# A change to a kernel

A Trainium2 kernel in raw Bass. Each change is traced through the code before it is run; then its result is given, and at the end why.

## The inputs

From the reference program:

~~~python
kernel_name = 'mk_metaformer_d2_conv_nchw128_r4_430bcb'
~~~

The reference program's inputs, by name, type and shape:

~~~text
x: float32 [8, 32, 16, 16]
L0_conv_freq_weights: float32 [32]
L0_conv_wq: float32 [32, 32]
L0_conv_bq: float32 [32]
L0_conv_wk: float32 [32, 32]
L0_conv_bk: float32 [32]
L0_conv_wv: float32 [32, 32]
L0_conv_bv: float32 [32]
L0_conv_wo: float32 [32, 32]
L0_conv_bo: float32 [32]
L0_ffn_ffn_w1: float32 [33, 19, 32, 128]
L0_ffn_ffn_b1: float32 [33, 19, 128]
L0_ffn_ffn_w2: float32 [33, 19, 128, 32]
L0_ffn_ffn_b2: float32 [33, 19, 32]
L0_ffn_wq: float32 [33, 19, 32, 32]
L0_ffn_wk: float32 [33, 19, 32, 32]
L0_ffn_wv: float32 [33, 19, 32, 32]
L0_ffn_wo: float32 [33, 19, 32, 32]
L0_ffn_attn_mask: bool [33, 19]
L0_ffn_ffn_mask: bool [33, 19]
L1_conv_w_off: float32 [54, 32, 3, 3]
L1_conv_b_off: float32 [54]
L1_conv_w: float32 [32, 32, 3, 3]
L1_conv_b: float32 [32]
L1_conv_gamma: float32 [32]
L1_conv_beta: float32 [32]
L1_ffn_gate_w: float32 [16, 32]
L1_ffn_gate_b: float32 [16]
L1_ffn_weight1: float32 [16, 33, 128]
L1_ffn_weight2: float32 [16, 129, 32]
~~~

## The kernel

This version passes the check below. Parts that the changes do not touch are left out, as marked.

~~~python
import concourse.bass as bass
from concourse import mybir
from contextlib import ExitStack
import numpy as np
B, C, H, W = 8, 32, 16, 16
N = H * W
P = 128
BP = P // C
J = B // BP
F = J * N
NH = N // P
STEPS, OPS = 33, 19
HID = 128
DG, K = 2, 3
TAPS = K * K
CG = C // DG
GK = DG * TAPS
OCH = 3 * GK
E, TOPK = 16, 8
QSCALE = float(C) ** -0.5
NEST = (3, 3, 2)
assert 2 * NEST[0] * NEST[1] * NEST[2] >= STEPS + 1
NONE = 4 * STEPS
TPAD = 32
OMBANK = (4, 7)
WROWS = 8
NWIN = 4
BLK = 64
FIRST, REST = slice(0, 1), slice(1, F)
FILL = (6, 4)
OPAD = 64
XROWS = H + 4
# ... lines 33 to 36 left out
ALU = mybir.AluOpType
ACT = mybir.ActivationFunctionType
AX = mybir.AxisListType
# ... lines 40 to 62 left out
def step_codes():
    return np.broadcast_to(4 * np.arange(STEPS)[None, :] - NONE, (OPS, STEPS)).astype(np.float32)
class Chain:
    def __init__(self, eng, sem):
        self.eng, self.sem, self.n = eng, sem, 0
# ... lines 68 to 71 left out
def metaformer_kernel(nc, a, out):
    _, CA = constants()
    NCST = max(e for _, e in CA.values())
    ctx = ExitStack()
    def sb(name, shape, dt=f32):
        return ctx.enter_context(nc.sbuf_tensor(name, shape, dt))
    sems = {}
    def sem(name):
        if name not in sems:
            sems[name] = ctx.enter_context(nc.semaphore(name))
        return sems[name]
    with ctx:
        cst = sb("cst", [P, NCST])
        def const(name):
            return cst[:, CA[name][0]:CA[name][1]]
        ident, meanm, fold = const("ident"), const("mean"), const("fold")
# ... lines 88 to 96 left out
        a4t = sb("a4t", [P, 4, P])
        r4 = sb("r4", [P, 4, P])
        acol = sb("acol", [P, 4])
        bqs = sb("bqs", [P, 1])
        bvrow = sb("bvrow", [P, C])
        q_sb = sb("q_sb", [P, BP, F])
        k_sb = sb("k_sb", [P, F])
        v_sb = sb("v_sb", [P, J * NH, P])
        negmax = sb("negmax", [P, B, NH])
        rowsum = sb("rowsum", [P, B, NH])
        rinv = sb("rinv", [P, B, NH])
        att = sb("att", [P, F])
# ... lines 109 to 123 left out
        woff = sb("woff", [P, K, OPAD])
        omc = sb("omc", [P, J, F])
        wc = sb("wc", [P, TAPS, BP, C])
# ... lines 127 to 141 left out
        smat = sb("smat", [P, 3, K3 * BP, P])
        smatT = sb("smatT", [P, 2, K3, BP, P])
        early = smat[:, :, :, :].rearrange("p r u n -> p (r u n)")
        probs = early[:, 0:2 * F].rearrange("p (r h m) -> p r h m", r=2, h=NH)
        probsT = early[:, 2 * F:4 * F].rearrange("p (r h m) -> p r h m", r=2, h=NH)
        relu = smatT[:, :, :, :, :].rearrange("p r k g n -> p (r k g n)")[:, 0:BP * F].rearrange(
            "p (g n) -> p g n", g=BP)
        samp = sb("samp", [P, 2, K3, P])
# ... lines 150 to 153 left out
        gw_n = sb("gw_n", [E, C])
        gwt = sb("gwt", [P, J, BP, J, E])
# ... lines 156 to 173 left out
        fin = sb("fin", [P, F])
        ps = ctx.enter_context(nc.psum_tensor("ps", [P, 8, 512], f32))
        LOOP = ["l_col", "l_done", "l_first", "l_hcol", "l_z_act", "l_z_dve", "l_hid", "l_relu_act", "l_relu_dve", "l_ffn", "l_h"]
        ATT = ["w", "proj", "q", "q1", "k", "v", "sc", "mx", "ex", "nrm", "pt", "pts", "av", "att", "wo", "fin", "dchain",
               "achain"]
        for n in LOOP:
            sem(n)
        for n in ATT:
            sem("r_" + n)
        loop_sems = range(sem(LOOP[0]).num, sem("r_" + ATT[-1]).num + 1)
# ... lines 184 to 193 left out
        def dr(name):
            return a[name]
        def every_pair(ap):
            return ap.unsqueeze(0).broadcast_to([BP, *ap.shape])
        def att_pe(pe, px, weights, between=None):
            S = lambda n: sem(px + n)
            wq_, wk_, wv_, wo_ = weights
            nc.tensor.matmul(ps[:, 0, :], wq_, u[:, :], start=True, stop=True).then_inc(S("proj"), 1)
            nc.tensor.matmul(ps[:, 1, :], wk_, u[:, :], start=True, stop=True).then_inc(S("proj"), 1)
            for i in range(J * NH):
                last = nc.tensor.matmul(ps[:, 2, i * P:(i + 1) * P], u[:, i * P:(i + 1) * P], wv_,
                                        start=True, stop=True)
            last.then_inc(S("proj"), 1)
            def scores(t):
                bp, j = t % BP, t // BP
                if t >= 2:
                    pe.wait_ge(S("ex"), 2 * (t - 1))
                pe.wait_ge(S("q1") if j else S("q"), bp + 1)
                pe.wait_ge(S("k"), j + 1)
                for h in range(NH):
                    q0 = j * N + h * P
                    last = nc.tensor.matmul(ps[:, 3 + t % 2, h * N:(h + 1) * N], q_sb[:, bp, q0:q0 + P],
                                            k_sb[:, j * N:(j + 1) * N], start=True, stop=True)
                last.then_inc(S("sc"), 1)
            def transposes(t):
                pe.wait_ge(S("nrm"), t + 1)
                if t >= 2:
                    pe.wait_ge(S("pts"), t - 1)
                for mh in range(NH):
                    for h in range(NH):
                        last = nc.tensor.transpose(ps[:, 5 + t % 2, mh * N + h * P:mh * N + (h + 1) * P],
                                                   probs[:, t % 2, h, mh * P:(mh + 1) * P], ident)
                last.then_inc(S("pt"), 1)
            def values(t):
                bp, j = t % BP, t // BP
                pe.wait_ge(S("pts"), t + 1)
                if t == 0:
                    pe.wait_ge(S("v"), 1)
                for mh in range(NH):
                    last = nc.tensor.matmul(ps[C * bp:C * bp + C, 7, j * N:(j + 1) * N],
                                            v_sb[:, j * NH + mh, C * bp:C * bp + C], probsT[:, t % 2, mh, :],
                                            start=(mh == 0), stop=(mh == NH - 1))
                last.then_inc(S("av"), 1)
            scores(0)
            scores(1)
            for t in range(B + 1):
                if between and t == BP - 1:
                    pe.wait_ge(S("q1"), BP)
                    between()
                if t + 2 < B:
                    scores(t + 2)
                if t == B - 1:
                    keep_clock(3, 3)
                if t < B:
                    transposes(t)
                else:
                    keep_clock(2, 3)
                if t >= 1:
                    values(t - 1)
            keep_clock(2, 3)
            pe.wait_ge(S("att"), 1)
            if between:
                pe.wait_ge(sem("c_wa"), BP + K)
            nc.tensor.matmul(ps[:, 0, :], wo_, att[:, :], start=True, stop=True).then_inc(S("wo"), 1)
            keep_clock(3, 7)
        def att_act(act, px, bq, bk, between=None):
            S = lambda n: sem(px + n)
            act.wait_ge(S("proj"), 2)
            for j in range(J):
                nc.scalar.activation(k_sb[:, j * N:j * N + N], ps[:, 1, j * N:j * N + N], ACT.Identity,
                                     bias=bk).then_inc(S("k"), 1)
            for t in range(B):
                if t < BP:
                    rows = slice(C * t, C * t + C)
                    act.wait_ge(S("q"), t + 1)
                    nc.scalar.activation(q_sb[rows, t, N:], ps[rows, 0, N:], ACT.Identity, scale=QSCALE,
                                         bias=bq if isinstance(bq, float) else bq[rows, :]).then_inc(S("q1"), 1)
                act.wait_ge(S("mx"), t + 1)
                if t >= 2:
                    act.wait_ge(S("pt"), t - 1)
                for h in range(NH):
                    nc.scalar.activation(probs[:, t % 2, h, :], ps[:, 3 + t % 2, h * N:(h + 1) * N], ACT.Exp,
                                         bias=negmax[:, t, h:h + 1],
                                         accum_out=rowsum[:, t, h:h + 1]).then_inc(S("ex"), 1)
                if t >= 1:
                    copy_probs(act, S, t - 1)
                if between:
                    between(t)
            copy_probs(act, S, B - 1)
        def copy_probs(act, S, t):
            act.wait_ge(S("pt"), t + 1)
            if t >= 2:
                act.wait_ge(S("av"), t - 1)
            nc.scalar.activation(probsT[:, t % 2, :, :], ps[:, 5 + t % 2, :], ACT.Copy).then_inc(S("pts"), 1)
        def table_step(link, t):
            am, fm_ = masks[:, 0, :], masks[:, 1, :]
            t0, t1 = table[:, 0, :], table[:, 1, :]
            if t == 0:
                link.eng.wait_ge(sem("ld_m"), 48)
                link(nc.vector.memset(table[:, :, STEPS:], 0.0))
                link(nc.vector.tensor_tensor(t1[:, 0:STEPS], am, fm_, ALU.max))
                link(nc.vector.scalar_tensor_tensor(out=t0[:, 0:STEPS], in0=am, scalar=2.0, in1=codes[:, :],
                                                    op0=ALU.mult, op1=ALU.add))
            elif t == 1:
                link(nc.vector.tensor_tensor(t0[:, 0:STEPS], t0[:, 0:STEPS], fm_, ALU.add))
                link(nc.vector.tensor_tensor(t0[:, 0:STEPS], t0[:, 0:STEPS], t1[:, 0:STEPS], ALU.mult))
            elif t < 5:
                for n in (2 * (t - 2), 2 * (t - 2) + 1):
                    d, (src_, dst) = 1 << n, ((t0, t1) if n % 2 == 0 else (t1, t0))
                    link(nc.vector.tensor_tensor(dst[:, 0:STEPS], src_[:, 0:STEPS], src_[:, d:d + STEPS], ALU.min))
            elif t == 5:
                nc.vector.tensor_scalar(nexts_op[:, :], t0[:, 0:STEPS + 1], float(NONE), None,
                                        ALU.add).then_inc(sem("table_op"), 1)
        def att_dve(dve, px, bq, bv, between=None):
            S = lambda n: sem(px + n)
            link = Chain(dve, S("dchain"))
            dve.wait_ge(sem("ld_cst"), 16)
            dve.wait_ge(S("proj"), 1)
            for g in range(BP):
                rows = slice(C * g, C * g + C)
                nc.vector.tensor_scalar(q_sb[rows, g, 0:N], ps[rows, 0, 0:N], bq[rows, :], QSCALE,
                                        ALU.add, ALU.mult).then_inc(S("q"), 1)
            dve.wait_ge(S("proj"), 3)
            if bv is None:
                nc.vector.tensor_copy(v_sb[:, :, :], ps[:, 2, :]).then_inc(S("v"), 1)
            else:
                nc.vector.tensor_tensor(v_sb[:, :, :].rearrange("p i (g c) -> p (i g) c", c=C),
                                        ps[:, 2, :].rearrange("p (i c) -> p i c", c=C),
                                        bv.unsqueeze(1).broadcast_to([P, J * NH * BP, C]),
                                        ALU.add).then_inc(S("v"), 1)
            def maxima(t):
                dve.wait_ge(S("sc"), t + 1)
                nc.vector.tensor_reduce(negmax[:, t, :], ps[:, 3 + t % 2, :].rearrange("p (h m) -> p h m", h=NH),
                                        AX.X, ALU.max, negate=True).then_inc(S("mx"), 1)
            maxima(0)
            maxima(1)
            for t in range(B):
                dve.wait_ge(S("ex"), 2 * (t + 1))
                link(nc.vector.reciprocal(rinv[:, t, :], rowsum[:, t, :]))
                for h in range(NH):
                    ins = nc.vector.tensor_scalar(probs[:, t % 2, h, :], probs[:, t % 2, h, :],
                                                  rinv[:, t, h:h + 1], None, ALU.mult)
                ins.then_inc(S("nrm"), 1)
                if t + 2 < B:
                    maxima(t + 2)
                if between:
                    between(link, t)
            dve.wait_ge(S("av"), B)
            nc.vector.tensor_copy(att[:, :], ps[:, 7, :]).then_inc(S("att"), 1)
            dve.wait_ge(S("wo"), 1)
        def keep_clock(n, bank, weights=ident, data=cst[:, 0:N]):
            for _ in range(n):
                nc.tensor.matmul(ps[:, bank, 0:N], weights, data, start=True, stop=True)
        def norm_pe(pe, i, bank, fills=(4, 4)):
            nc.tensor.matmul(ps[:, 5, :], meanm, x[:, :], start=True, stop=True).then_inc(sem("norm_mean"), 1)
            keep_clock(fills[0], bank)
            pe.wait_ge(sem("norm_sq"), i)
            nc.tensor.matmul(ps[:, 6, :], meanm, sq[:, :], start=True, stop=True).then_inc(sem("norm_var"), 1)
            keep_clock(fills[1], bank)
        def norm_act(act, i, eps):
            if i != 3:
                act.wait_ge(sem("norm_xc"), i)
                nc.scalar.activation(sq[:, :], xc[:, :], ACT.Square).then_inc(sem("norm_sq"), 1)
            act.wait_ge(sem("norm_var"), i)
            nc.scalar.activation(rstd[:, :], ps[:, 6, :], ACT.Ln, bias=eps).then_inc(sem("norm_ln"), 1)
            act.wait_ge(sem("norm_ln"), i)
            nc.scalar.activation(rstd[:, :], rstd[:, :], ACT.Exp, scale=-0.5).then_inc(sem("norm_rstd"), 1)
# ... lines 361 to 363 left out
        def norm_dve(dve, i):
            deviations(dve, i)
            dve.wait_ge(sem("norm_rstd"), i)
        def recurrent(eng, body):
            cur = eng.alloc_register("cur")
            op = eng.alloc_register("op")
            code = eng.alloc_register("code")
            at = eng.alloc_register("at")
            wi = eng.alloc_register("wi")
            has_att = eng.alloc_register("has_att")
            has_ffn = eng.alloc_register("has_ffn")
            eng.reg_mov(cur, 0)
            with eng.Fori(0, NEST[0]), eng.If_cmp(cur, STEPS + 1, "IS_LT"), \
                    eng.Fori(0, NEST[1]), eng.If_cmp(cur, STEPS + 1, "IS_LT"), eng.Fori(0, NEST[2]):
                for p in range(2):
                    with eng.If_cmp(cur, STEPS + 1, "IS_LT"):
                        body.start(eng)
                        eng.load(op, topi[0:1, 0:1])
                        eng.reg_mul(at, op, STEPS + 1)
                        eng.reg_add(at, at, cur)
                        ati = eng.snap(at, min_val=0, max_val=OPS * (STEPS + 1) - 1)
                        eng.load(code, nexts[0:1, bass.ds(ati, 1)])
                        eng.reg_alu(cur, code, 2, ALU.logical_shift_right)
                        eng.reg_mul(wi, cur, OPS)
                        eng.reg_add(wi, wi, op)
                        eng.reg_add(cur, cur, 1)
                        eng.reg_alu(has_ffn, code, 1, ALU.bitwise_and)
                        eng.reg_alu(has_att, code, 2, ALU.bitwise_and)
                        with eng.If_cmp(code, NONE, "IS_LT"):
                            body.begin(eng)
                            with eng.If_cmp(has_att, 0, "IS_NE"):
                                body.attention(eng, wi, p)
                            with eng.If_cmp(has_ffn, 0, "IS_NE"):
                                body.ffn(eng, wi, p)
                            with eng.If_cmp(has_ffn, 0, "IS_EQ"):
                                body.no_ffn(eng, p)
                        with eng.If_cmp(code, NONE, "IS_GE"):
                            body.finish(eng)
# ... lines 402 to 409 left out
            def begin(self, sp):
                pass
            def attention(self, sp, wi, p):
                i = sp.snap(wi, min_val=0, max_val=STEPS * OPS - 1)
                w4 = dr("L0_ffn_w4")[bass.ds(i, 1), :, :].rearrange("o c d -> (o c) d")
                sp.dma_start(rs4[:, :, :].rearrange("p a c -> p (a c)"), every_pair(w4)).then_inc(
                    sem("l_attn_w_%d" % p), 16)
            def ffn(self, sp, wi, p):
                i = sp.snap(wi, min_val=0, max_val=STEPS * OPS - 1)
                step = lambda name: dr("L0_ffn_ffn_" + name)[bass.ds(i, 1)]
                l_w2 = sem("l_w2_%d" % p)
                sp.dma_start(w1[:, p, :], every_pair(step("w1").rearrange("o c d -> (o c) d"))).then_inc(
                    sem("l_w1_%d" % p), 16)
                sp.dma_start(w2b1[:, p, :], step("w2b1").rearrange("o c d -> (o c) d")).then_inc(l_w2, 16)
                sp.dma_start(b2[:, p:p + 1], every_pair(step("b2").rearrange("o (c k) -> (o c) k", k=1))).then_inc(l_w2, 16)
            def no_ffn(self, sp, p):
                pass
            def finish(self, sp):
                pass
        class PEBody:
# ... lines 430 to 433 left out
            def begin(self, pe):
                pe.wait_ge(sem("clear_pe"), 1)
                pe.sem_clear(sem("clear_pe"))
            def attention(self, pe, wi, p):
                keep_clock(4, 7)
                pe.wait_ge(sem("r_w"), 1)
                att_pe(pe, "r_", [r4[:, n, :] for n in range(4)])
                pe.wait_ge(sem("r_fin"), 1)
            def ffn(self, pe, wi, p):
                keep_clock(FILL[p], 7)
                w2 = w2b1[:, p, 0:C]
                pe.wait_ge(sem("l_z_act"), 2)
                pe.wait_ge(sem("l_z_dve"), 2)
                def hidden(g):
                    rows = slice(2 * C * (g // 2), 2 * C * (g // 2) + 2 * C)
                    nc.tensor.matmul(ps[:, g, :], w1z[rows, g % 2, :], u[rows, :],
                                     start=True, stop=True).then_inc(sem("l_hid"), 1)
                hidden(0)
                hidden(1)
                pe.wait_ge(sem("l_w2_%d" % p), 32)
                pe.wait_ge(sem("l_relu_act"), 1)
                nc.tensor.matmul(ps[0:C, 6, 0:1], w2, relu[:, 0, 0:1], start=True, stop=True).then_inc(sem("l_first"), 1)
                hidden(2)
                pe.wait_ge(sem("l_hcol"), 1)
                nc.tensor.matmul(ps[0:1, 5, 0:C], hcol[:, :], ident[0:C, 0:C],
                                 start=True, stop=True).then_inc(sem("l_col"), 1)
                hidden(3)
                for g in range(BP):
                    pe.wait_ge(sem("l_relu_dve" if g % 2 else "l_relu_act"), g // 2 + 1)
                    last = nc.tensor.matmul(ps[C * g:C * g + C, 4, :], w2, relu[:, g, :],
                                            start=True, stop=True)
                last.then_inc(sem("l_ffn"), 1)
            def no_ffn(self, pe, p):
                nc.tensor.matmul(ps[0:1, 5, 0:C], u[0:C, 0:1], ident[0:C, 0:C],
                                 start=True, stop=True).then_inc(sem("l_col"), 1)
            def finish(self, pe):
                pe.wait_ge(sem("b_x"), 1)
                norm_pe(pe, 3, 7, (2, 2))
        class ACTBody:
# ... lines 473 to 475 left out
            def begin(self, act):
                pass
            def attention(self, act, wi, p):
                att_act(act, "r_", 0.0, 0.0)
            def ffn(self, act, wi, p):
                act.wait_ge(sem("zero_r4"), 2)
                act.wait_ge(sem("l_w1_%d" % p), 16)
                spread_w1(lambda o, i: nc.scalar.activation(o, i, ACT.Copy), 0, p, "l_z_act")
                act.wait_ge(sem("l_w2_%d" % p), 32)
                for g in (0, 2):
                    act.wait_ge(sem("l_hid"), g + 1)
                    nc.scalar.activation(relu[:, g, :], ps[:, g, :], ACT.Relu,
                                         bias=w2b1[:, p, C:C + 1]).then_inc(sem("l_relu_act"), 1)
                act.sem_inc(sem("l_done"), 1)
            def no_ffn(self, act, p):
                act.sem_inc(sem("l_done"), 1)
            def finish(self, act):
                pass
        class DVEBody:
            def start(self, dve):
                pass
            def begin(self, dve):
                pass
            def attention(self, dve, wi, p):
                dve.wait_ge(sem("l_attn_w_%d" % p), 16)
                dve.wait_ge(sem("zero_r4"), 1)
                for g in range(BP):
                    rows = slice(C * g, C * g + C)
                    last = nc.vector.tensor_copy(r4[rows, :, rows], rs4[rows, :, :])
                last.then_inc(sem("r_w"), 1)
                att_dve(dve, "r_", zero, None)
                nc.vector.tensor_copy(u[:, :], ps[:, 0, :]).then_inc(sem("r_fin"), 1)
                dve.wait_ge(sem("r_fin"), 1)
            def ffn(self, dve, wi, p):
                dve.wait_ge(sem("zero_r4"), 2)
                dve.wait_ge(sem("l_w1_%d" % p), 16)
                spread_w1(nc.vector.tensor_copy, 1, p, "l_z_dve")
                dve.wait_ge(sem("l_w2_%d" % p), 32)
                def hidden(g):
                    dve.wait_ge(sem("l_hid"), g + 1)
                    nc.vector.tensor_scalar(relu[:, g, :], ps[:, g, :], w2b1[:, p, C:C + 1], 0.0,
                                            ALU.add, ALU.max).then_inc(sem("l_relu_dve"), 1)
                hidden(1)
                dve.wait_ge(sem("l_first"), 1)
                nc.vector.tensor_scalar(hcol[:, :], ps[0:C, 6, 0:1], b2[0:C, p:p + 1], None,
                                        ALU.add).then_inc(sem("l_hcol"), 1)
                self.pick(dve)
                hidden(3)
                dve.wait_ge(sem("l_ffn"), 1)
                nc.vector.tensor_scalar(u[:, :], ps[:, 4, :], b2[:, p:p + 1], None, ALU.add).then_inc(sem("l_h"), 1)
                dve.wait_ge(sem("l_h"), 1)
                self.end(dve, p)
# ... lines 528 to 545 left out
        def pick_op(dve, name):
            link = Chain(dve, sem(name))
            link(nc.vector.max(top[:, :], ps[0:1, 5, 0:OPS]))
            link(nc.vector.max_index(topi[:, :], top[:, :], ps[0:1, 5, 0:OPS]))
            dve.sem_inc(sem("go_pe"), 1)
            dve.sem_inc(sem("go_sp"), 1)
# ... lines 552 to 554 left out
        def by_act(bp, k):
            return (bp * K + k) % 2 == 0
        def copies(j, eng):
            return (j + 1) * sum(by_act(g, k) == (eng == 0) for g in range(BP) for k in range(K))
# ... lines 559 to 573 left out
        def on_pool(n):
            return n % 4 == 3
# ... lines 576 to 593 left out
        def y_count(nw, jh, w):
            return jh * nw + w + nw - 1
# ... lines 596 to 712 left out
            def transposes(n):
                if on_pool(n):
                    pe.wait_ge(sem("s_wp"), n // 4 + 1)
                else:
                    pe.wait_ge(sem("s_wd"), n - (n + 1) // 4 + 1)
                if n >= 2:
                    pe.wait_ge(sem("s_smt"), n - 1)
                for kk in range(K3):
                    for bp in range(BP):
                        last = nc.tensor.transpose(ps[:, 3 * (n % 2) + kk, bp * P:(bp + 1) * P],
                                                   smat[:, n % 3, kk * BP + bp, :], ident)
                last.then_inc(sem("s_tr"), 1)
# ... lines 725 to 768 left out
        def _(sp):
            sp.dma_start(x[:, :], dr("x")).then_inc(sem("ld_x"), 16)
            sp.dma_start(cst[:, :], dr("cst")).then_inc(sem("ld_cst"), 16)
            sp.dma_start(a4[:, :, :], every_pair(dr("L0_conv_w4"))).then_inc(sem("ld_a"), 16)
            sp.dma_start(acol[:, :], every_pair(dr("L0_conv_col"))).then_inc(sem("ld_a"), 16)
            sp.dma_start(bvrow[:, :], dr("L0_conv_bv").partition_broadcast(P)).then_inc(sem("ld_a"), 16)
            sp.dma_start(masks[:, 0, :], dr("L0_ffn_attn_mask")).then_inc(sem("ld_m"), 16)
            sp.dma_start(masks[:, 1, :], dr("L0_ffn_ffn_mask")).then_inc(sem("ld_m"), 16)
            sp.dma_start(codes[:, :], dr("codes")).then_inc(sem("ld_m"), 16)
            sp.wait_ge(sem("table_op"), 1)
            sp.dma_start(nexts[0:1, :].rearrange("a (o s) -> a o s", o=OPS), nexts_op[:, :]).then_inc(sem("table"), 16)
            sp.wait_ge(sem("table"), 16)
            recurrent(sp, SPBody())
            for j in range(J):
                half = slice(j * N, j * N + N)
                sp.wait_ge(sem("out_ready"), j + 1)
                sp.dma_start(out[:, half], fin[:, half]).then_inc(sem("stored"), 16)
            sp.wait_ge(sem("stored"), 16 * J)
        @block.gpsimd
        def _(pool):
            nc.gpsimd.memset(a4t[:, :, :], 0.0).then_inc(sem("zero_a4"), 1)
            nc.gpsimd.memset(q_sb[:, :, :], 0.0).then_inc(sem("zero_a4"), 1)
            nc.gpsimd.memset(r4[:, :, :], 0.0).then_inc(sem("zero_r4"), 1)
            nc.gpsimd.memset(w1z[:, :, :], 0.0).then_inc(sem("zero_r4"), 1)
            pool.dma_start(woff_n[:, :], dr("L1_conv_w_off").rearrange("o c a b -> o (c a b)")).then_inc(sem("ld_c"), 16)
            pool.dma_start(wc_n[:, :], dr("L1_conv_w").rearrange("o c a b -> o (c a b)")).then_inc(sem("ld_c"), 16)
            pool.dma_start(gw_n[:, :], dr("L1_ffn_gate_w")).then_inc(sem("ld_c"), 16)
            pool.dma_start(boff[:, :], dr("L1_conv_b_off").partition_broadcast(P)).then_inc(sem("ld_c"), 16)
            nc.gpsimd.memset(xwin[:, :, :, :], 0.0).then_inc(sem("zero_c"), 1)
            nc.gpsimd.memset(woff[:, :, :], 0.0).then_inc(sem("zero_c"), 1)
            nc.gpsimd.memset(wc[:, :, :, :], 0.0).then_inc(sem("zero_c"), 1)
            nc.gpsimd.memset(gwt[:, :, :, :, :], 0.0).then_inc(sem("zero_c"), 1)
            nc.gpsimd.memset(xs[:, :, :, :, :], 0.0).then_inc(sem("zero_c"), 1)
            nc.gpsimd.memset(xt[:, :, :, :, :, :], 0.0).then_inc(sem("zero_c"), 1)
            pool.wait_ge(sem("zero_c"), 6)
            nc.gpsimd.memset(pooled[C:C + 1, :, :], 1.0).then_inc(sem("zero_c"), 1)
            pool.dma_start(ccol[:, :], every_pair(dr("L1_conv_col"))).then_inc(sem("ld_d"), 16)
            pool.dma_start(gb[:, :], dr("L1_ffn_gate_b").rearrange("(e k) -> e k", k=1).unsqueeze(0).broadcast_to(
                [B, E, 1])).then_inc(sem("ld_d"), 16)
            pool.dma_start(ew1[:, :, :], dr("L1_ffn_weight1").rearrange("e d h -> d e h")).then_inc(sem("ld_d"), 16)
            w2_ = dr("L1_ffn_weight2").rearrange("e h o -> h e o")
            pool.dma_start(ew2[:, :, :], w2_[0:HID, :, :]).then_inc(sem("ld_d"), 16)
            pool.dma_start(eb2[:, :], dr("L1_ffn_weight2")[:, HID, :].unsqueeze(0).broadcast_to(
                [B, E, C])).then_inc(sem("ld_d"), 16)
            by_fit(pool, lambda wins: sample_pool(pool, wins))
        @block.scalar
        def _(act):
            nc.scalar.preload_act_table_set("natural_log_exp_and_others")
            act.wait_ge(sem("ld_cst"), 16)
            norm_act(act, 1, eps6)
            def weights_of_3(t):
                if t == BP:
                    act.wait_ge(sem("c_w"), 1)
                    act.wait_ge(sem("zero_c"), 7)
                if t >= BP:
                    g = t - BP
                    rows = slice(C * g, C * g + C)
                    if g < K:
                        taps = ps[0:C, 0, 0:TAPS * OCH].rearrange("c (i k o) -> c k i o", k=K, o=OCH)
                        nc.scalar.activation(woff[rows, :, 0:OCH], taps[:, g, :, :], ACT.Copy).then_inc(sem("c_wa"), 1)
                    nc.scalar.activation(wc[rows, :, g, :], ps[0:C, 1, 0:TAPS * C].rearrange("c (t o) -> c t o", o=C),
                                         ACT.Copy).then_inc(sem("c_wa"), 1)
            act.wait_ge(sem("a_bqs"), 1)
            att_act(act, "a_", bqs, acol[:, 2:3], weights_of_3)
            norm_act(act, 2, eps5)
            act.wait_ge(sem("table"), 16)
            recurrent(act, ACTBody())
            norm_act(act, 3, eps6)
            for j in range(J):
                act.wait_ge(sem("c_u"), j + 1)
                spread(lambda o, i: nc.scalar.activation(o, i, ACT.Copy), j, 0, "c_xsa")
            def channels_first(j):
                act.wait_ge(sem("c_omc"), j + 1)
                nc.scalar.activation(omc[:, j, :], ps[:, j, :], ACT.Copy).then_inc(sem("c_omcs"), 1)
            def exp_mask(j):
                act.wait_ge(sem("c_oms"), j + 1)
                i = slice(NH * BP * j, NH * BP * j + NH * BP)
                nc.scalar.activation(msk[:, i, :], om[:, i, 2 * GK:], ACT.Exp, scale=-1.0).then_inc(sem("c_me"), 1)
            channels_first(0)
            exp_mask(0)
            channels_first(1)
            tent_y(act, 0)
            tent_x(act, 0)
            exp_mask(1)
            windows(lambda o, i: nc.scalar.activation(o, i, ACT.Copy), act, "c_xt", NWIN, "c_xts")
            def run(wins):
                if len(wins) > 1:
                    windows(lambda o, i: nc.scalar.activation(o, i, ACT.Copy), act, "s_xt", 2, "s_xts")
                sample_act(act, wins)
            by_fit(act, run)
            act.wait_ge(sem("c_var"), 1)
            link = Chain(act, sem("a_main"))
            link(nc.scalar.activation(bn[:, 2:3], ps[:, 1, 0:1], ACT.Ln, bias=eps5))
            nc.scalar.activation(bn[:, 3:4], bn[:, 2:3], ACT.Exp, scale=-0.5).then_inc(sem("c_rs"), 1)
            norm_act(act, 4, eps5)
            act.wait_ge(sem("e_ut"), 1)
            nc.scalar.activation(ut[:, :, :].rearrange("p i c -> p (i c)"), ps[:, 1, :], ACT.Copy).then_inc(sem("e_uts"), 1)
            act.wait_ge(sem("e_max"), 1)
            nc.scalar.activation(pr[:, :], lg[:, :], ACT.Exp, bias=lnm[:, 0:1], accum_out=lnm[:, 1:2]).then_inc(sem("e_ex"), 1)
            act.wait_ge(sem("e_h"), 1)
            nc.scalar.activation(hid[:, :, :].rearrange("p e b -> p (e b)"), ps[:, 4, 0:E * B], ACT.Gelu).then_inc(sem("e_hid"), 1)
        @block.tensor
        def _(pe):
            pe.wait_ge(sem("zero_a4"), 1)
# ... lines 873 to 878 left out
            def weights_of_3():
                pe.wait_ge(sem("ld_c"), 64)
                for tap in range(TAPS):
                    nc.tensor.transpose(ps[0:C, 0, tap * OCH:(tap + 1) * OCH], woff_n[:, tap::TAPS], ident[0:OCH, 0:OCH])
                for tap in range(TAPS):
                    nc.tensor.transpose(ps[0:C, 1, tap * C:(tap + 1) * C], wc_n[:, tap::TAPS], ident[0:C, 0:C])
                nc.tensor.transpose(ps[0:C, 1, TAPS * C:TAPS * C + E], gw_n[:, :], ident[0:E, 0:E]).then_inc(sem("c_w"), 1)
            att_pe(pe, "a_", [a4t[:, n, :] for n in range(4)], weights_of_3)
            pe.wait_ge(sem("a_x"), 1)
            norm_pe(pe, 2, 7)
            pe.wait_ge(sem("b_u"), 1)
            nc.tensor.matmul(ps[0:1, 5, 0:C], u[0:C, 0:1], ident[0:C, 0:C], start=True, stop=True).then_inc(sem("b_col"), 1)
            pe.wait_ge(sem("table"), 16)
            keep_clock(3, 7)
            recurrent(pe, PEBody())
            pe.wait_ge(sem("c_wd"), 1)
            def positions_first(j):
                pe.wait_ge(sem("c_omcs"), j + 1)
                for h in range(NH):
                    for i in range(2):
                        c0 = i * N + h * P
                        last = nc.tensor.transpose(ps[:, OMBANK[j], (2 * h + i) * P:(2 * h + i + 1) * P],
                                                   omc[:, j, c0:c0 + P], ident)
                last.then_inc(sem("c_om"), 1)
# ... lines 903 to 964 left out
            pe.wait_ge(sem("e_os"), 1)
            nc.tensor.transpose(ps[:, 6, 0:C], eo[:, :, :].rearrange("o b e -> o (b e)"), ident[0:C, 0:C]).then_inc(sem("e_ot"), 1)
            pe.wait_ge(sem("e_ol"), 1)
            for j in range(J):
# ... lines 969 to 972 left out
        def _(dve):
            dve.wait_ge(sem("ld_x"), 16)
            link = Chain(dve, sem("d_main"))
            def weights_of_1():
                dve.wait_ge(sem("ld_a"), 16 * 3)
                nc.vector.tensor_scalar(bqs[:, :], acol[:, 1:2], QSCALE, None, ALU.mult).then_inc(sem("a_bqs"), 1)
                link(nc.vector.transpose(a4s[:, :, :].rearrange("p a b -> p (a b)"),
                                         a4[:, :, :].rearrange("p a b -> p (a b)")))
                dve.wait_ge(sem("zero_a4"), 2)
                for g in range(BP):
                    rows = slice(C * g, C * g + C)
                    last = nc.vector.tensor_copy(a4t[rows, :, rows], a4s[rows, :, :])
                last.then_inc(sem("a_w"), 1)
# ... lines 986 to 988 left out
            nc.vector.scalar_tensor_tensor(out=u[:, :], in0=xc[:, :], scalar=acol[:, 0:1], in1=rstd[:, :],
                                           op0=ALU.mult, op1=ALU.mult).then_inc(sem("a_u"), 1)
            att_dve(dve, "a_", acol[:, 1:2], bvrow[:, :], table_step)
            nc.vector.scalar_tensor_tensor(out=x[:, :], in0=ps[:, 0, :], scalar=acol[:, 3:4], in1=x[:, :],
                                           op0=ALU.add, op1=ALU.add).then_inc(sem("a_x"), 1)
            dve.wait_ge(sem("c_w"), 1)
            for g in range(BP):
                for j in range(J):
                    last = nc.vector.tensor_copy(gwt[C * g:C * g + C, j, g, j, :], ps[0:C, 1, TAPS * C:TAPS * C + E])
            last.then_inc(sem("c_wd"), 1)
            dve.wait_ge(sem("a_x"), 1)
            norm_dve(dve, 2)
            for cols in (FIRST, REST):
                nc.vector.tensor_tensor(u[:, cols], xc[:, cols], rstd[:, cols], ALU.mult).then_inc(sem("b_u"), 1)
            dve.wait_ge(sem("b_u"), 2)
            dve.wait_ge(sem("b_col"), 1)
            pick_op(dve, "d_pick")
            dve.sem_inc(sem("clear_pe"), 1)
            dve.sem_inc(sem("go_act"), 1)
            dve.wait_ge(sem("table"), 16)
            recurrent(dve, DVEBody())
            dve.wait_ge(sem("b_x"), 1)
            dve.wait_ge(sem("zero_c"), 7)
            dve.wait_ge(sem("ld_c"), 64)
            link(nc.vector.tensor_tensor(offb[:, :], boff[:, :], const("base"), ALU.add))
# ... lines 1014 to 1093 left out
def pair_major(v):
    return np.asarray(v).reshape(BP, J, C, N).transpose(0, 2, 1, 3).reshape(P, F)
def kernel(**inputs):
# ... lines 1097 to 1110 left out
    for name, v in inputs.items():
# ... lines 1112 to 1117 left out
        aps[name] = nc.dram_tensor(f"in_{name}", v.shape, mybir.dt.from_np(v.dtype), kind="ExternalInput").ap()
    out = nc.dram_tensor("out", (P, F), f32, kind="ExternalOutput").ap()
# ... lines 1120 to 1123 left out
~~~

## The check

Each version is built for the chip and then run in the instruction-level simulator with its race detector on. The run must end, and the outputs must be finite and agree with the reference within bounds. A version can fail by a data race, a semaphore race, a deadlock, NaN or inf, wrong values, a read of memory that it has not written, or a refusal by the build. The simulator fills memory that was never written with NaN and refuses most reads of bytes that still belong to an earlier tile. The race detector takes semaphore waits and drains, with what follows from them, as order. Queue order serves between TensorE's matmuls and transposes, except in the row-tile case below; on another engine it does not order a compute instruction's write after an earlier compute instruction's read, whatever the distance. It also counts as data races, when nothing orders them, two engines on one PSUM bank and 32-partition quadrant, reads included; two matmuls from different row tiles of one tiling mode into one bank and quadrant; and two Pool instructions in which different Q7 cores both read or both write the same 16 partitions, the cores being counted from each operand's start partition. A wait on an engine's compute instruction covers its earlier compute instructions. Most reads of SBUF or PSUM bytes last written under another tensor's name are refused, padding included.

## Change 1, to the kernel above

~~~diff
--- before.py
+++ after.py
@@ -97,9 +97,8 @@
         a4t = sb("a4t", [P, 4, P])
         r4 = sb("r4", [P, 4, P])
         acol = sb("acol", [P, 4])
-        bqs = sb("bqs", [P, 1])
         bvrow = sb("bvrow", [P, C])
-        q_sb = sb("q_sb", [P, BP, F])
+        q_sb = sb("q_sb", [P, F])
         k_sb = sb("k_sb", [P, F])
         v_sb = sb("v_sb", [P, J * NH, P])
         negmax = sb("negmax", [P, B, NH])
@@ -142,8 +141,8 @@
         smat = sb("smat", [P, 3, K3 * BP, P])
         smatT = sb("smatT", [P, 2, K3, BP, P])
         early = smat[:, :, :, :].rearrange("p r u n -> p (r u n)")
-        probs = early[:, 0:2 * F].rearrange("p (r h m) -> p r h m", r=2, h=NH)
-        probsT = early[:, 2 * F:4 * F].rearrange("p (r h m) -> p r h m", r=2, h=NH)
+        probs = early[:, 0:4 * F].rearrange("p (r h m) -> p r h m", r=4, h=NH)
+        probsT = early[:, 4 * F:8 * F].rearrange("p (r h m) -> p r h m", r=4, h=NH)
         relu = smatT[:, :, :, :, :].rearrange("p r k g n -> p (r k g n)")[:, 0:BP * F].rearrange(
             "p (g n) -> p g n", g=BP)
         samp = sb("samp", [P, 2, K3, P])
@@ -174,7 +173,7 @@
         fin = sb("fin", [P, F])
         ps = ctx.enter_context(nc.psum_tensor("ps", [P, 8, 512], f32))
         LOOP = ["l_col", "l_done", "l_first", "l_hcol", "l_z_act", "l_z_dve", "l_hid", "l_relu_act", "l_relu_dve", "l_ffn", "l_h"]
-        ATT = ["w", "proj", "q", "q1", "k", "v", "sc", "mx", "ex", "nrm", "pt", "pts", "av", "att", "wo", "fin", "dchain",
+        ATT = ["w", "proj", "q", "k", "v", "sc", "mx", "ex", "nrm", "pt", "pts", "av", "att", "wo", "fin", "dchain",
                "achain"]
         for n in LOOP:
             sem(n)
@@ -195,7 +194,7 @@
             return a[name]
         def every_pair(ap):
             return ap.unsqueeze(0).broadcast_to([BP, *ap.shape])
-        def att_pe(pe, px, weights, between=None):
+        def att_pe(pe, px, weights):
             S = lambda n: sem(px + n)
             wq_, wk_, wv_, wo_ = weights
             nc.tensor.matmul(ps[:, 0, :], wq_, u[:, :], start=True, stop=True).then_inc(S("proj"), 1)
@@ -204,87 +203,79 @@
                 last = nc.tensor.matmul(ps[:, 2, i * P:(i + 1) * P], u[:, i * P:(i + 1) * P], wv_,
                                         start=True, stop=True)
             last.then_inc(S("proj"), 1)
-            def scores(t):
-                bp, j = t % BP, t // BP
-                if t >= 2:
-                    pe.wait_ge(S("ex"), 2 * (t - 1))
-                pe.wait_ge(S("q1") if j else S("q"), bp + 1)
+            def scores(j, pair):
+                pe.wait_ge(S("q"), j + 1)
                 pe.wait_ge(S("k"), j + 1)
+                if j:
+                    pe.wait_ge(S("ex"), 2 * (2 * pair + 2))
                 for h in range(NH):
                     q0 = j * N + h * P
-                    last = nc.tensor.matmul(ps[:, 3 + t % 2, h * N:(h + 1) * N], q_sb[:, bp, q0:q0 + P],
-                                            k_sb[:, j * N:(j + 1) * N], start=True, stop=True)
-                last.then_inc(S("sc"), 1)
+                    for bp in (2 * pair, 2 * pair + 1):
+                        rows = slice(C * bp, C * bp + C)
+                        last = nc.tensor.matmul(ps[:, 3 + bp, h * N:(h + 1) * N], q_sb[rows, q0:q0 + P],
+                                                k_sb[rows, j * N:(j + 1) * N], start=True, stop=True)
+                        if h == NH - 1:
+                            last.then_inc(S("sc"), 1)
             def transposes(t):
                 pe.wait_ge(S("nrm"), t + 1)
                 if t >= 2:
                     pe.wait_ge(S("pts"), t - 1)
                 for mh in range(NH):
                     for h in range(NH):
-                        last = nc.tensor.transpose(ps[:, 5 + t % 2, mh * N + h * P:mh * N + (h + 1) * P],
-                                                   probs[:, t % 2, h, mh * P:(mh + 1) * P], ident)
+                        last = nc.tensor.transpose(ps[:, t % 2, mh * N + h * P:mh * N + (h + 1) * P],
+                                                   probs[:, t % 4, h, mh * P:(mh + 1) * P], ident)
                 last.then_inc(S("pt"), 1)
-            def values(t):
-                bp, j = t % BP, t // BP
-                pe.wait_ge(S("pts"), t + 1)
-                if t == 0:
-                    pe.wait_ge(S("v"), 1)
+            def values(pair):
+                j, t = pair // 2, 2 * pair
+                pe.wait_ge(S("pts"), t + 2)
                 for mh in range(NH):
-                    last = nc.tensor.matmul(ps[C * bp:C * bp + C, 7, j * N:(j + 1) * N],
-                                            v_sb[:, j * NH + mh, C * bp:C * bp + C], probsT[:, t % 2, mh, :],
-                                            start=(mh == 0), stop=(mh == NH - 1))
+                    for bp in (t % BP, t % BP + 1):
+                        last = nc.tensor.matmul(ps[C * bp:C * bp + C, 7, j * N:(j + 1) * N],
+                                                v_sb[:, j * NH + mh, C * bp:C * bp + C], probsT[:, bp, mh, :],
+                                                start=(mh == 0), stop=(mh == NH - 1))
                 last.then_inc(S("av"), 1)
-            scores(0)
-            scores(1)
-            for t in range(B + 1):
-                if between and t == BP - 1:
-                    pe.wait_ge(S("q1"), BP)
-                    between()
-                if t + 2 < B:
-                    scores(t + 2)
-                if t == B - 1:
-                    keep_clock(3, 3)
-                if t < B:
-                    transposes(t)
+            scores(0, 0)
+            scores(0, 1)
+            pe.wait_ge(S("q"), J)
+            pe.wait_ge(S("k"), J)
+            pe.wait_ge(S("v"), 1)
+            keep_clock(4, 2)
+            for pair in range(B // 2):
+                transposes(2 * pair)
+                keep_clock(1, 2)
+                transposes(2 * pair + 1)
+                if pair < 2:
+                    scores(1, pair)
                 else:
-                    keep_clock(2, 3)
-                if t >= 1:
-                    values(t - 1)
-            keep_clock(2, 3)
-            pe.wait_ge(S("att"), 1)
-            if between:
-                pe.wait_ge(sem("c_wa"), BP + K)
-            nc.tensor.matmul(ps[:, 0, :], wo_, att[:, :], start=True, stop=True).then_inc(S("wo"), 1)
+                    keep_clock(2, 2)
+                values(pair)
+            for j in range(J):
+                pe.wait_ge(S("att"), j + 1)
+                nc.tensor.matmul(ps[:, 0, j * N:(j + 1) * N], wo_, att[:, j * N:(j + 1) * N],
+                                 start=True, stop=True).then_inc(S("wo"), 1)
             keep_clock(3, 7)
-        def att_act(act, px, bq, bk, between=None):
+        def att_act(act, px, bk):
             S = lambda n: sem(px + n)
             act.wait_ge(S("proj"), 2)
             for j in range(J):
                 nc.scalar.activation(k_sb[:, j * N:j * N + N], ps[:, 1, j * N:j * N + N], ACT.Identity,
                                      bias=bk).then_inc(S("k"), 1)
             for t in range(B):
-                if t < BP:
-                    rows = slice(C * t, C * t + C)
-                    act.wait_ge(S("q"), t + 1)
-                    nc.scalar.activation(q_sb[rows, t, N:], ps[rows, 0, N:], ACT.Identity, scale=QSCALE,
-                                         bias=bq if isinstance(bq, float) else bq[rows, :]).then_inc(S("q1"), 1)
                 act.wait_ge(S("mx"), t + 1)
-                if t >= 2:
-                    act.wait_ge(S("pt"), t - 1)
+                if t >= 4:
+                    act.wait_ge(S("pt"), t - 3)
                 for h in range(NH):
-                    nc.scalar.activation(probs[:, t % 2, h, :], ps[:, 3 + t % 2, h * N:(h + 1) * N], ACT.Exp,
+                    nc.scalar.activation(probs[:, t % 4, h, :], ps[:, 3 + t % BP, h * N:(h + 1) * N], ACT.Exp,
                                          bias=negmax[:, t, h:h + 1],
                                          accum_out=rowsum[:, t, h:h + 1]).then_inc(S("ex"), 1)
                 if t >= 1:
                     copy_probs(act, S, t - 1)
-                if between:
-                    between(t)
             copy_probs(act, S, B - 1)
         def copy_probs(act, S, t):
             act.wait_ge(S("pt"), t + 1)
-            if t >= 2:
-                act.wait_ge(S("av"), t - 1)
-            nc.scalar.activation(probsT[:, t % 2, :, :], ps[:, 5 + t % 2, :], ACT.Copy).then_inc(S("pts"), 1)
+            if t >= 4:
+                act.wait_ge(S("av"), (t - 4) // 2 + 1)
+            nc.scalar.activation(probsT[:, t % 4, :, :], ps[:, t % 2, :], ACT.Copy).then_inc(S("pts"), 1)
         def table_step(link, t):
             am, fm_ = masks[:, 0, :], masks[:, 1, :]
             t0, t1 = table[:, 0, :], table[:, 1, :]
@@ -309,9 +300,9 @@
             link = Chain(dve, S("dchain"))
             dve.wait_ge(sem("ld_cst"), 16)
             dve.wait_ge(S("proj"), 1)
-            for g in range(BP):
-                rows = slice(C * g, C * g + C)
-                nc.vector.tensor_scalar(q_sb[rows, g, 0:N], ps[rows, 0, 0:N], bq[rows, :], QSCALE,
+            for j in range(J):
+                half = slice(j * N, j * N + N)
+                nc.vector.tensor_scalar(q_sb[:, half], ps[:, 0, half], bq, QSCALE,
                                         ALU.add, ALU.mult).then_inc(S("q"), 1)
             dve.wait_ge(S("proj"), 3)
             if bv is None:
@@ -323,24 +314,27 @@
                                         ALU.add).then_inc(S("v"), 1)
             def maxima(t):
                 dve.wait_ge(S("sc"), t + 1)
-                nc.vector.tensor_reduce(negmax[:, t, :], ps[:, 3 + t % 2, :].rearrange("p (h m) -> p h m", h=NH),
+                nc.vector.tensor_reduce(negmax[:, t, :], ps[:, 3 + t % BP, :].rearrange("p (h m) -> p h m", h=NH),
                                         AX.X, ALU.max, negate=True).then_inc(S("mx"), 1)
             maxima(0)
             maxima(1)
+            def attended(j):
+                dve.wait_ge(S("av"), 2 * (j + 1))
+                half = slice(j * N, j * N + N)
+                nc.vector.tensor_copy(att[:, half], ps[:, 7, half]).then_inc(S("att"), 1)
             for t in range(B):
                 dve.wait_ge(S("ex"), 2 * (t + 1))
                 link(nc.vector.reciprocal(rinv[:, t, :], rowsum[:, t, :]))
                 for h in range(NH):
-                    ins = nc.vector.tensor_scalar(probs[:, t % 2, h, :], probs[:, t % 2, h, :],
+                    ins = nc.vector.tensor_scalar(probs[:, t % 4, h, :], probs[:, t % 4, h, :],
                                                   rinv[:, t, h:h + 1], None, ALU.mult)
                 ins.then_inc(S("nrm"), 1)
                 if t + 2 < B:
                     maxima(t + 2)
                 if between:
                     between(link, t)
-            dve.wait_ge(S("av"), B)
-            nc.vector.tensor_copy(att[:, :], ps[:, 7, :]).then_inc(S("att"), 1)
-            dve.wait_ge(S("wo"), 1)
+            attended(0)
+            attended(1)
         def keep_clock(n, bank, weights=ident, data=cst[:, 0:N]):
             for _ in range(n):
                 nc.tensor.matmul(ps[:, bank, 0:N], weights, data, start=True, stop=True)
@@ -476,7 +470,7 @@
             def begin(self, act):
                 pass
             def attention(self, act, wi, p):
-                att_act(act, "r_", 0.0, 0.0)
+                att_act(act, "r_", 0.0)
             def ffn(self, act, wi, p):
                 act.wait_ge(sem("zero_r4"), 2)
                 act.wait_ge(sem("l_w1_%d" % p), 16)
@@ -504,6 +498,7 @@
                     last = nc.vector.tensor_copy(r4[rows, :, rows], rs4[rows, :, :])
                 last.then_inc(sem("r_w"), 1)
                 att_dve(dve, "r_", zero, None)
+                dve.wait_ge(sem("r_wo"), J)
                 nc.vector.tensor_copy(u[:, :], ps[:, 0, :]).then_inc(sem("r_fin"), 1)
                 dve.wait_ge(sem("r_fin"), 1)
             def ffn(self, dve, wi, p):
@@ -787,7 +782,6 @@
         @block.gpsimd
         def _(pool):
             nc.gpsimd.memset(a4t[:, :, :], 0.0).then_inc(sem("zero_a4"), 1)
-            nc.gpsimd.memset(q_sb[:, :, :], 0.0).then_inc(sem("zero_a4"), 1)
             nc.gpsimd.memset(r4[:, :, :], 0.0).then_inc(sem("zero_r4"), 1)
             nc.gpsimd.memset(w1z[:, :, :], 0.0).then_inc(sem("zero_r4"), 1)
             pool.dma_start(woff_n[:, :], dr("L1_conv_w_off").rearrange("o c a b -> o (c a b)")).then_inc(sem("ld_c"), 16)
@@ -816,21 +810,18 @@
             nc.scalar.preload_act_table_set("natural_log_exp_and_others")
             act.wait_ge(sem("ld_cst"), 16)
             norm_act(act, 1, eps6)
-            def weights_of_3(t):
-                if t == BP:
-                    act.wait_ge(sem("c_w"), 1)
-                    act.wait_ge(sem("zero_c"), 7)
-                if t >= BP:
-                    g = t - BP
-                    rows = slice(C * g, C * g + C)
-                    if g < K:
-                        taps = ps[0:C, 0, 0:TAPS * OCH].rearrange("c (i k o) -> c k i o", k=K, o=OCH)
-                        nc.scalar.activation(woff[rows, :, 0:OCH], taps[:, g, :, :], ACT.Copy).then_inc(sem("c_wa"), 1)
-                    nc.scalar.activation(wc[rows, :, g, :], ps[0:C, 1, 0:TAPS * C].rearrange("c (t o) -> c t o", o=C),
-                                         ACT.Copy).then_inc(sem("c_wa"), 1)
-            act.wait_ge(sem("a_bqs"), 1)
-            att_act(act, "a_", bqs, acol[:, 2:3], weights_of_3)
+            act.wait_ge(sem("ld_a"), 16 * 3)
+            att_act(act, "a_", acol[:, 2:3])
             norm_act(act, 2, eps5)
+            act.wait_ge(sem("c_w"), 1)
+            act.wait_ge(sem("zero_c"), 3)
+            taps = ps[0:C, 0, 0:TAPS * OCH].rearrange("c (i k o) -> c k i o", k=K, o=OCH)
+            for g in range(BP):
+                rows = slice(C * g, C * g + C)
+                if g < K:
+                    nc.scalar.activation(woff[rows, :, 0:OCH], taps[:, g, :, :], ACT.Copy).then_inc(sem("c_wa"), 1)
+                nc.scalar.activation(wc[rows, :, g, :], ps[0:C, 1, 0:TAPS * C].rearrange("c (t o) -> c t o", o=C),
+                                     ACT.Copy).then_inc(sem("c_wa"), 1)
             act.wait_ge(sem("table"), 16)
             recurrent(act, ACTBody())
             norm_act(act, 3, eps6)
@@ -883,13 +874,16 @@
                 for tap in range(TAPS):
                     nc.tensor.transpose(ps[0:C, 1, tap * C:(tap + 1) * C], wc_n[:, tap::TAPS], ident[0:C, 0:C])
                 nc.tensor.transpose(ps[0:C, 1, TAPS * C:TAPS * C + E], gw_n[:, :], ident[0:E, 0:E]).then_inc(sem("c_w"), 1)
-            att_pe(pe, "a_", [a4t[:, n, :] for n in range(4)], weights_of_3)
-            pe.wait_ge(sem("a_x"), 1)
+            att_pe(pe, "a_", [a4t[:, n, :] for n in range(4)])
+            pe.wait_ge(sem("a_x"), J)
             norm_pe(pe, 2, 7)
             pe.wait_ge(sem("b_u"), 1)
             nc.tensor.matmul(ps[0:1, 5, 0:C], u[0:C, 0:1], ident[0:C, 0:C], start=True, stop=True).then_inc(sem("b_col"), 1)
+            weights_of_3()
             pe.wait_ge(sem("table"), 16)
             keep_clock(3, 7)
+            pe.wait_ge(sem("c_wa"), BP + K)
+            pe.wait_ge(sem("c_wd"), 1)
             recurrent(pe, PEBody())
             pe.wait_ge(sem("c_wd"), 1)
             def positions_first(j):
@@ -975,10 +969,9 @@
             link = Chain(dve, sem("d_main"))
             def weights_of_1():
                 dve.wait_ge(sem("ld_a"), 16 * 3)
-                nc.vector.tensor_scalar(bqs[:, :], acol[:, 1:2], QSCALE, None, ALU.mult).then_inc(sem("a_bqs"), 1)
                 link(nc.vector.transpose(a4s[:, :, :].rearrange("p a b -> p (a b)"),
                                          a4[:, :, :].rearrange("p a b -> p (a b)")))
-                dve.wait_ge(sem("zero_a4"), 2)
+                dve.wait_ge(sem("zero_a4"), 1)
                 for g in range(BP):
                     rows = slice(C * g, C * g + C)
                     last = nc.vector.tensor_copy(a4t[rows, :, rows], a4s[rows, :, :])
@@ -989,14 +982,12 @@
             nc.vector.scalar_tensor_tensor(out=u[:, :], in0=xc[:, :], scalar=acol[:, 0:1], in1=rstd[:, :],
                                            op0=ALU.mult, op1=ALU.mult).then_inc(sem("a_u"), 1)
             att_dve(dve, "a_", acol[:, 1:2], bvrow[:, :], table_step)
-            nc.vector.scalar_tensor_tensor(out=x[:, :], in0=ps[:, 0, :], scalar=acol[:, 3:4], in1=x[:, :],
-                                           op0=ALU.add, op1=ALU.add).then_inc(sem("a_x"), 1)
-            dve.wait_ge(sem("c_w"), 1)
-            for g in range(BP):
-                for j in range(J):
-                    last = nc.vector.tensor_copy(gwt[C * g:C * g + C, j, g, j, :], ps[0:C, 1, TAPS * C:TAPS * C + E])
-            last.then_inc(sem("c_wd"), 1)
-            dve.wait_ge(sem("a_x"), 1)
+            for j in range(J):
+                half = slice(j * N, j * N + N)
+                dve.wait_ge(sem("a_wo"), j + 1)
+                nc.vector.scalar_tensor_tensor(out=x[:, half], in0=ps[:, 0, half], scalar=acol[:, 3:4], in1=x[:, half],
+                                               op0=ALU.add, op1=ALU.add).then_inc(sem("a_x"), 1)
+            dve.wait_ge(sem("a_x"), J)
             norm_dve(dve, 2)
             for cols in (FIRST, REST):
                 nc.vector.tensor_tensor(u[:, cols], xc[:, cols], rstd[:, cols], ALU.mult).then_inc(sem("b_u"), 1)
@@ -1005,6 +996,12 @@
             pick_op(dve, "d_pick")
             dve.sem_inc(sem("clear_pe"), 1)
             dve.sem_inc(sem("go_act"), 1)
+            dve.wait_ge(sem("zero_c"), 4)
+            dve.wait_ge(sem("c_w"), 1)
+            for g in range(BP):
+                for j in range(J):
+                    last = nc.vector.tensor_copy(gwt[C * g:C * g + C, j, g, j, :], ps[0:C, 1, TAPS * C:TAPS * C + E])
+            last.then_inc(sem("c_wd"), 1)
             dve.wait_ge(sem("table"), 16)
             recurrent(dve, DVEBody())
             dve.wait_ge(sem("b_x"), 1)
~~~

### Trace

1. The diff, hunk by hunk.
- SBUF: `bqs` removed; `q_sb` becomes [P, F].
- `probs` and `probsT` get 4 slots each inside `early`.
- Semaphore `q1` removed.
- `att_pe`: loses `between`; scores are K=32 row-tile matmuls into banks 3+bp; transposes go to banks 0/1; `values` works on pairs in bank 7; `wo` is split in halves of bank 0; `keep_clock` uses bank 2.
- `att_act`, `copy_probs`: q copy removed, slots t%4, waits on `pt` and `av` moved.
- `att_dve`: q in halves, maxima from bank 3+t%4, `attended(j)`, wait on `wo` removed.
- ACTBody signature; DVEBody waits `r_wo` >= J.
- Pool: memset of `q_sb` removed, so `zero_a4` reaches 1.
- ACT, PE, DVE mains: `weights_of_3` and its copies out of banks 0/1 move after norm 2; the `x` update is split in halves with `a_wo` and `a_x`.

2. Sizes. BP=4, J=2, N=256, F=512, NH=2, B=8. `early` needs 8*F = 4096 elements; `smat` holds 3*K3*4*128 = 1536*K3 per partition. The definition of K3 is left out; the old `transposes(n)` uses bank `3 * (n % 2) + kk`, which suggests 3 and so 4608 elements, enough. One bank is 512 fp32, so halves j=0 and j=1 of `ps[:, 0, :]` and `ps[:, 7, :]` lie in the same bank.

3. Scores. Operands `q_sb[rows, ...]` and `k_sb[rows, ...]` start at partition 0, 32, 64 or 96, the same for both, and output covers 128 partitions of bank 3+bp. Do two row tiles share a bank? bp=0..3 give banks 3, 4, 5, 6, one each. `sc` counts: scores(0,0) gives 1, 2 (bp 0, 1), scores(0,1) gives 3, 4, scores(1,0) gives 5, 6, scores(1,1) gives 7, 8. `maxima(t)` waits t+1 and reads bank 3+t%4: t=0 bank 3, t=4 bank 3 at count 5, t=7 bank 6 at count 8. Reuse: scores(1,0) waits `ex` >= 4, the exps of t=0, 1; scores(1,1) waits `ex` >= 8. Those exps waited `mx`, so the maxima reads are covered too. `q_sb` is written whole by DVE in two halves before `pe.wait_ge(S("q"), j + 1)`, so the lost memset leaves no unwritten read, and `zero_a4` is waited at 1.

4. Banks 0, 1, 2 reused. The transposes overwrite q (bank 0) and k (bank 1); `keep_clock(4, 2)` overwrites v. PE first waits `q` >= 2, `k` >= 2, `v` >= 1, which closes all three. transposes(t) for t >= 2 waits `pts` >= t-1, the copy of t-2 from the same bank. `probs` slot t%4: exp(4) waits `pt` >= 1, exp(7) waits `pt` >= 4, matching transposes 0 and 3.

5. `probsT` and values. values(pair) waits `pts` >= 2*pair+2 and reads slots t%4, t%4+1: pair 0 slots 0, 1; pair 3 slots 2, 3. copy(4) and copy(5) wait `av` >= 1, copy(6) and copy(7) wait `av` >= 2. The interleaved groups sit on different quadrants; the Trainium skill, "PSUM — Partial Sum Buffer", states that such groups in one bank are independent.

6. Deadlock? transposes(1) needs `nrm` 2, hence exp(1); ACT runs exp(0), exp(1), then copy(0) which waits `pt` 1, available. values(0) needs copy(1), after exp(2), which needs `mx` 3; maxima(2) follows `nrm` 1 and `sc` 3. exp(4) needs `mx` 5, from scores(1,0), issued before values(0). copy(3) follows exp(4); values(1) needs it and gets it. exp(6) needs scores(1,1), issued before values(1). No cycle forms.

7. `attended(0)` against values(3), bank 7. `attended(0)` does `dve.wait_ge(S("av"), 2 * (j + 1))`, so `av` >= 2, then reads `ps[:, 7, 0:256]` on all four quadrants. It stands after the DVE loop, whose last trip waits `ex` >= 16 and raises `nrm` to 8. What do these waits cover on PE? exp(7) waited `pt` >= 4 and `mx` >= 8; the copy(5) before it on ACT waited `pt` >= 6, i.e. transposes(5). values(2) and values(3) come after that in PE order. values(2) writes `ps[0:64, 7, 256:512]` and values(3) writes `ps[64:128, 7, 256:512]`. Does anything place them before the DVE read? That takes `av` >= 3 or 4; the wait is 2. Does anything place them after it? values(3) waits only `pts` >= 8, which follows from `nrm` 8 through transposes(7) and copy(7); `nrm` 8 is raised before `attended(0)`. PE's `att` wait comes after values(3). So the DVE read of bank 7 and PE's writes into bank 7, same quadrants, other columns, are unordered. The check counts two engines on one bank and quadrant as a race, and the same PSUM page says a different address in the same bank and quadrant still collides. The old code waited `av` >= B before reading bank 7.

8. `wo` halves, bank 0. The first `wo` matmul waits `att` >= 1 and follows values(3), which waited `pts` 8, so ACT's reads of bank 0 are over. In the main DVE block, j=0 waits `a_wo` >= 1 and reads `ps[:, 0, 0:256]`. PE's second matmul writes `ps[:, 0, 256:512]` after `att` >= 2, which DVE raises before that read. The read waits only `a_wo` 1, and PE does not wait `a_x` until afterwards. This is a second unordered pair on one bank, all quadrants. In the loop, `r_wo` >= J closes the same read.

9. `keep_clock(3, 7)` after `wo` follows `att` >= 2, so both bank 7 reads are finished.

10. Moved weight copies. PE's `weights_of_3()` writes banks 0/1 after `a_x` >= 2, which covers the x update. ACT then reads `ps[0:C, 1, 0:288]` after `c_w`, and DVE reads `ps[0:C, 1, 288:304]` after `c_w`. Neither waits for the other: `c_wa` and `c_wd` are waited by PE alone in the printed lines. Two engines read bank 1, quadrant 0, and reads count, so this is a third conflict. The waits `zero_c` >= 3 and >= 4 pick the `wc` and `gwt` memsets by count on one engine; `c_wa` totals 3+4 = 7 = BP+K.

11. The start of the PE block, `deviations`, `pick` and `end` are left out and are not relied on.

12. Weighing. The build appears to accept the operands, and counts and schedule close in steps 3 to 6. First met is step 7, in the `a_` attention: the DVE read of bank 7 against values(2) and values(3), unordered on every schedule. Steps 8 and 10 follow with the same kind of fault. The forecast is a data race by PSUM bank conflict.

Verdict before the run: it fails with a data race (chance of passing: 3 in 100).

### Result

The version failed with a data race.

~~~text
PsumBankConflict: PSUM bank conflict (core 0): DVE READ(ps) and the earlier PE WRITE(ps) both use PSUM bank 7, partitions 0-31, and nothing orders them: the earlier instruction is PE instruction #79 and engine DVE is only synchronized with PE instructions through #74.
Prior Instruction I-1111 :  PE Matmult out=[dt.float32@ps_set+3840:[[4096, 32], [1, 256]]] in=[dt.float32@smat_set+2304:[[4608, 128], [1, 256]], dt.float32@v_sb_set+384:[[512, 128], [1, 32]]] start_tensor_calc=False stop_tensor_calc=True tile_size=(128, 32) tile_position=(0, 0) 
Current Instruction I-3438 : DVE TensorCopy wait:S[a_av]>=2 out=[dt.float32@att_set:[[512, 128], [1, 256]]] in=[dt.float32@ps_set+3584:[[4096, 128], [1, 256]]]  update:S[a_att]++1
~~~

## Trying a fix

Step 7 found it: DVE's `a_av` >= 2 reaches PE only through #74, while #79, a matmul of `values(2)`, writes bank 7 at offset 3840, partitions 0-31. All four `values` calls must be counted. Steps 8 and 10 name the same slip in banks 0 and 1, mended too.

~~~diff
--- before.py
+++ after.py
@@ -320,5 +320,5 @@
             maxima(1)
             def attended(j):
-                dve.wait_ge(S("av"), 2 * (j + 1))
+                dve.wait_ge(S("av"), B // 2)
                 half = slice(j * N, j * N + N)
                 nc.vector.tensor_copy(att[:, half], ps[:, 7, half]).then_inc(S("att"), 1)
@@ -985,5 +985,5 @@
             for j in range(J):
                 half = slice(j * N, j * N + N)
-                dve.wait_ge(sem("a_wo"), j + 1)
+                dve.wait_ge(sem("a_wo"), J)
                 nc.vector.scalar_tensor_tensor(out=x[:, half], in0=ps[:, 0, half], scalar=acol[:, 3:4], in1=x[:, half],
                                                op0=ALU.add, op1=ALU.add).then_inc(sem("a_x"), 1)
@@ -998,5 +998,5 @@
             dve.sem_inc(sem("go_act"), 1)
             dve.wait_ge(sem("zero_c"), 4)
-            dve.wait_ge(sem("c_w"), 1)
+            dve.wait_ge(sem("c_wa"), BP + K)
             for g in range(BP):
                 for j in range(J):
~~~

`av` ends at 4, `a_wo` at 2 and `c_wa` at 7, so each wait is exact. PE raises the first two without needing the reads they delay, and ACT raises `c_wa` after `c_w`, so the last wait still covers the weight transposes. No cycle forms. What remains is a hidden fault in left-out lines, such as a user that relied on ACT's old `zero_c` 7 or on a removed order. Passing is likely. Chance of passing: 83 in 100.

The patched version passed the check.

The run confirms that with the three new waits the check finds no conflict; it was in the simulator, not on a chip. The try misreads #74: `a_av` >= 2 by itself reaches only the last matmul of `values(1)`. By program order #74 is the last instruction of `transposes(5)`, with two `keep_clock` matmuls and two of `values(2)` between it and #79; DVE reaches it through `ex` >= 16 and the `pt` >= 6 that ACT waited for in copy(5), as step 7 traced. The patch cures the fault. It gives up overlap: `attended(0)` no longer runs beside `values(2)` and `values(3)`, the first `x` half waits for both `wo` matmuls, and the `gwt` copies wait for ACT's weight copies. The `a_wo` and `c_wa` hunks were not tested alone.

## Why change 1 failed

The deciding rule is the check's own: two engines on one PSUM bank and quadrant need an order, reads included. Before the change, one read of bank 7 waited `av` >= B, after every `values` call.

The Trainium skill, "PSUM — Partial Sum Buffer", agrees: disjoint columns still collide, giving `PSUM_COLLISION` and wrong reads, so a run of the failing version on the chip could go wrong whenever the accesses overlap in time (not run).

The trace in hindsight. Step 7 decided it and named both writers; the message reports `values(2)`. Step 2 rested on a guess, since the definition of K3 is left out; the row length 4608 of `smat_set` in the message confirms K3 = 3, enough for 4096 elements. The result settles that the build accepts the row-tile operands. The conflicts of steps 8 and 10 were not reported, as the run stopped earlier; the patched version orders both.

To carry over. When a PSUM read is split into column parts and a part gets a smaller wait, check that every other engine's access to that bank and quadrant is still ordered before or after that part, by that wait or by another. Disjoint columns of one bank and quadrant give no protection.
